# Rework of semaphore credits, one-hot id prefetch and MLP placement in the pipelined DLRM tower kernel

A Trainium2 kernel in raw Bass, reviewed for correctness before it was run.

## The reference

~~~python
import numpy as np
import jax
import jax.numpy as jnp
def _softmax(x, axis=-1):
    return jax.nn.softmax(x, axis=axis)
def _gelu(x):
    return jax.nn.gelu(x, approximate=True)
def _silu(x):
    return jax.nn.silu(x)
def _sigmoid(x):
    return jax.nn.sigmoid(x)
def _layernorm(x, axis=-1, eps=1e-05):
    m = jnp.mean(x, axis=axis, keepdims=True)
    v = jnp.var(x, axis=axis, keepdims=True)
    return (x - m) / jnp.sqrt(v + eps)
def _scatter_add(tgt, idx, src, axis=0):
    return tgt.at[idx].add(src)
def _segment_sum(src, seg, n):
    return jax.ops.segment_sum(src, seg, n)
kernel_name = 'mk_dlrm_tower_d1_rec_r8_2e50d0'
def setup_inputs(seed: int=0):
    np.random.seed(seed)
    _w = jnp.asarray
    def _rec_inputs():
        import jax
        import jax.numpy as jnp
        _tk = jax.random.key(seed)
        dense_ctx = jax.random.normal(jax.random.fold_in(_tk, 190), (2048, 16), jnp.float32)
        ids = jnp.stack([jax.random.randint(jax.random.fold_in(_tk, 200 + f), (2048,), 0, v, jnp.int32) for f, v in enumerate([1250, 12500, 1000, 1000, 1250, 1250, 1000, 1000, 1000, 125000, 12500, 12500, 1000, 12500, 1250, 12500, 1000, 1250, 1250, 1000, 12500, 1250, 1000, 12500, 1000, 12500, 1000])], axis=1)
        tbl_0 = 0.05 * jax.random.normal(jax.random.fold_in(_tk, 500 + 0), (1250, 128), jnp.float32)
        tbl_1 = 0.05 * jax.random.normal(jax.random.fold_in(_tk, 500 + 1), (12500, 128), jnp.float32)
        tbl_2 = 0.05 * jax.random.normal(jax.random.fold_in(_tk, 500 + 2), (1000, 128), jnp.float32)
        tbl_3 = 0.05 * jax.random.normal(jax.random.fold_in(_tk, 500 + 3), (1000, 128), jnp.float32)
        tbl_4 = 0.05 * jax.random.normal(jax.random.fold_in(_tk, 500 + 4), (1250, 128), jnp.float32)
        tbl_5 = 0.05 * jax.random.normal(jax.random.fold_in(_tk, 500 + 5), (1250, 128), jnp.float32)
        tbl_6 = 0.05 * jax.random.normal(jax.random.fold_in(_tk, 500 + 6), (1000, 128), jnp.float32)
        tbl_7 = 0.05 * jax.random.normal(jax.random.fold_in(_tk, 500 + 7), (1000, 128), jnp.float32)
        tbl_8 = 0.05 * jax.random.normal(jax.random.fold_in(_tk, 500 + 8), (1000, 128), jnp.float32)
        tbl_9 = 0.05 * jax.random.normal(jax.random.fold_in(_tk, 500 + 9), (125000, 128), jnp.float32)
        tbl_10 = 0.05 * jax.random.normal(jax.random.fold_in(_tk, 500 + 10), (12500, 128), jnp.float32)
        tbl_11 = 0.05 * jax.random.normal(jax.random.fold_in(_tk, 500 + 11), (12500, 128), jnp.float32)
        tbl_12 = 0.05 * jax.random.normal(jax.random.fold_in(_tk, 500 + 12), (1000, 128), jnp.float32)
        tbl_13 = 0.05 * jax.random.normal(jax.random.fold_in(_tk, 500 + 13), (12500, 128), jnp.float32)
        tbl_14 = 0.05 * jax.random.normal(jax.random.fold_in(_tk, 500 + 14), (1250, 128), jnp.float32)
        tbl_15 = 0.05 * jax.random.normal(jax.random.fold_in(_tk, 500 + 15), (12500, 128), jnp.float32)
        tbl_16 = 0.05 * jax.random.normal(jax.random.fold_in(_tk, 500 + 16), (1000, 128), jnp.float32)
        tbl_17 = 0.05 * jax.random.normal(jax.random.fold_in(_tk, 500 + 17), (1250, 128), jnp.float32)
        tbl_18 = 0.05 * jax.random.normal(jax.random.fold_in(_tk, 500 + 18), (1250, 128), jnp.float32)
        tbl_19 = 0.05 * jax.random.normal(jax.random.fold_in(_tk, 500 + 19), (1000, 128), jnp.float32)
        tbl_20 = 0.05 * jax.random.normal(jax.random.fold_in(_tk, 500 + 20), (12500, 128), jnp.float32)
        tbl_21 = 0.05 * jax.random.normal(jax.random.fold_in(_tk, 500 + 21), (1250, 128), jnp.float32)
        tbl_22 = 0.05 * jax.random.normal(jax.random.fold_in(_tk, 500 + 22), (1000, 128), jnp.float32)
        tbl_23 = 0.05 * jax.random.normal(jax.random.fold_in(_tk, 500 + 23), (12500, 128), jnp.float32)
        tbl_24 = 0.05 * jax.random.normal(jax.random.fold_in(_tk, 500 + 24), (1000, 128), jnp.float32)
        tbl_25 = 0.05 * jax.random.normal(jax.random.fold_in(_tk, 500 + 25), (12500, 128), jnp.float32)
        tbl_26 = 0.05 * jax.random.normal(jax.random.fold_in(_tk, 500 + 26), (1000, 128), jnp.float32)
        _rk = jax.random.fold_in(_tk, 7)
        W_top1 = 0.0521996 * jax.random.normal(jax.random.fold_in(_tk, 801), (367, 512), jnp.float32)
        W_top2 = 0.0441942 * jax.random.normal(jax.random.fold_in(_tk, 802), (512, 256), jnp.float32)
        W_top3 = 0.0625 * jax.random.normal(jax.random.fold_in(_tk, 803), (256, 1), jnp.float32)
        b_top1 = jnp.zeros((512,), jnp.float32)
        b_top2 = jnp.zeros((256,), jnp.float32)
        return (dense_ctx, ids, tbl_0, tbl_1, tbl_2, tbl_3, tbl_4, tbl_5, tbl_6, tbl_7, tbl_8, tbl_9, tbl_10, tbl_11, tbl_12, tbl_13, tbl_14, tbl_15, tbl_16, tbl_17, tbl_18, tbl_19, tbl_20, tbl_21, tbl_22, tbl_23, tbl_24, tbl_25, tbl_26, W_top1, b_top1, W_top2, b_top2, W_top3)
    dense_ctx, ids, tbl_0, tbl_1, tbl_2, tbl_3, tbl_4, tbl_5, tbl_6, tbl_7, tbl_8, tbl_9, tbl_10, tbl_11, tbl_12, tbl_13, tbl_14, tbl_15, tbl_16, tbl_17, tbl_18, tbl_19, tbl_20, tbl_21, tbl_22, tbl_23, tbl_24, tbl_25, tbl_26, W_top1, b_top1, W_top2, b_top2, W_top3 = _rec_inputs()
    def _L0_rec_setup():
        import jax, jax.numpy as jnp
        import numpy as np
        def _tri_indices(num_feas):
            return np.array([i * num_feas + j for j in range(1, num_feas) for i in range(j)], dtype=np.int32)
        key = jax.random.key(seed)
        batch, num_feas, embed_dim = (2048, 27, 128)
        inputs = jax.random.normal(key, (batch, num_feas, embed_dim), dtype=jnp.float32)
        return {'inputs': inputs, 'num_feas': num_feas}
    _L0_rec_all = _L0_rec_setup()
    _L0_rec_in = {k: v for k, v in _L0_rec_all.items() if k in ()}
    del _L0_rec_all
    return {'dense_ctx': dense_ctx, 'ids': ids, 'tbl_0': tbl_0, 'tbl_1': tbl_1, 'tbl_2': tbl_2, 'tbl_3': tbl_3, 'tbl_4': tbl_4, 'tbl_5': tbl_5, 'tbl_6': tbl_6, 'tbl_7': tbl_7, 'tbl_8': tbl_8, 'tbl_9': tbl_9, 'tbl_10': tbl_10, 'tbl_11': tbl_11, 'tbl_12': tbl_12, 'tbl_13': tbl_13, 'tbl_14': tbl_14, 'tbl_15': tbl_15, 'tbl_16': tbl_16, 'tbl_17': tbl_17, 'tbl_18': tbl_18, 'tbl_19': tbl_19, 'tbl_20': tbl_20, 'tbl_21': tbl_21, 'tbl_22': tbl_22, 'tbl_23': tbl_23, 'tbl_24': tbl_24, 'tbl_25': tbl_25, 'tbl_26': tbl_26, 'W_top1': W_top1, 'b_top1': b_top1, 'W_top2': W_top2, 'b_top2': b_top2, 'W_top3': W_top3}
def reference(dense_ctx, ids, tbl_0, tbl_1, tbl_2, tbl_3, tbl_4, tbl_5, tbl_6, tbl_7, tbl_8, tbl_9, tbl_10, tbl_11, tbl_12, tbl_13, tbl_14, tbl_15, tbl_16, tbl_17, tbl_18, tbl_19, tbl_20, tbl_21, tbl_22, tbl_23, tbl_24, tbl_25, tbl_26, W_top1, b_top1, W_top2, b_top2, W_top3):
    import jax
    import jax.numpy as jnp
    def _L0_rec_ref(inputs, num_feas):
        import jax, jax.numpy as jnp
        import numpy as np
        def _tri_indices(num_feas):
            return np.array([i * num_feas + j for j in range(1, num_feas) for i in range(j)], dtype=np.int32)
        dot = jnp.einsum('bnd,bmd->bnm', inputs, inputs)
        idx = jnp.asarray(_tri_indices(num_feas))
        flat = dot.reshape(inputs.shape[0], num_feas * num_feas)
        return flat[:, idx]
    e = jnp.stack([tbl_0[ids[:, 0]], tbl_1[ids[:, 1]], tbl_2[ids[:, 2]], tbl_3[ids[:, 3]], tbl_4[ids[:, 4]], tbl_5[ids[:, 5]], tbl_6[ids[:, 6]], tbl_7[ids[:, 7]], tbl_8[ids[:, 8]], tbl_9[ids[:, 9]], tbl_10[ids[:, 10]], tbl_11[ids[:, 11]], tbl_12[ids[:, 12]], tbl_13[ids[:, 13]], tbl_14[ids[:, 14]], tbl_15[ids[:, 15]], tbl_16[ids[:, 16]], tbl_17[ids[:, 17]], tbl_18[ids[:, 18]], tbl_19[ids[:, 19]], tbl_20[ids[:, 20]], tbl_21[ids[:, 21]], tbl_22[ids[:, 22]], tbl_23[ids[:, 23]], tbl_24[ids[:, 24]], tbl_25[ids[:, 25]], tbl_26[ids[:, 26]]], axis=1)
    z = _L0_rec_ref(e, 27)
    z = z.reshape(z.shape[0], -1)
    h = jnp.concatenate([z, dense_ctx], axis=1)
    h = jnp.maximum(h @ W_top1 + b_top1, 0.0)
    h = jnp.maximum(h @ W_top2 + b_top2, 0.0)
    y = h @ W_top3
    return y
_drawn_inputs = setup_inputs
def setup_inputs(seed=0):
    import zlib
    import numpy as np
    out = dict(_drawn_inputs(seed))
    spreads = {'b_top1': (0.0, 0.1), 'b_top2': (0.0, 0.1)}
    factors = {}
    for name, (base, spread) in spreads.items():
        noise = np.random.default_rng([zlib.crc32(name.encode()), seed]).standard_normal(out[name].shape)
        drawn = base * np.exp(spread * noise) if base else spread * noise
        out[name] = jnp.asarray(drawn.astype(out[name].dtype))
    for name, factor in factors.items():
        out[name] = (out[name] * factor).astype(out[name].dtype)
    return out
~~~

## The kernel before

This version passed the check below.

~~~python
import concourse.bass as bass
from concourse import mybir
from contextlib import ExitStack
P = 128
BATCH, D = 2048, 128
FEATURES = 27
DENSE = 16
SIZES = [1250, 12500, 1000, 1000, 1250, 1250, 1000, 1000, 1000, 125000, 12500, 12500, 1000, 12500, 1250,
         12500, 1000, 1250, 1250, 1000, 12500, 1250, 1000, 12500, 1000, 12500, 1000]
ONEHOT = [2, 3, 6, 7, 8, 12, 16, 19]
GATHERED = [f for f in range(FEATURES) if f not in ONEHOT]
SLOTS = GATHERED + ONEHOT
NG, NO = len(GATHERED), len(ONEHOT)
BLK = 256
BLOCKS = BATCH // BLK
TILES = BLK // P
QUAD = 4
NQ = BLK // QUAD
PAD = P // QUAD
VOCAB = 1000
CHUNKS = 8
VP = VOCAB // CHUNKS
HALF = CHUNKS // 2
GROUPS = [range(a, min(a + 4, NG)) for a in range(0, NG, 4)]
NGR = len(GROUPS)
PAIRS_OH = NO // 2
LEAD_UNITS = PAIRS_OH
BLOCK_UNITS = TILES * NGR + PAIRS_OH
QUADS_BANK = 4
UNIT_BANKS = 2
UNIT_Q = QUADS_BANK * UNIT_BANKS
UNITS = NQ // UNIT_Q
UNITS_TILE = UNITS // TILES
SQ = FEATURES * FEATURES
H1, H2 = 512, 256
M1, M2 = H1 // P, H2 // P
MLP_STEPS = M1 + M2 + 1
STRIDE = FEATURES + 1
KMAX = 13
I_CHUNKS = [(0, 9), (9, 18), (18, 26)]
DENSE_HALF = DENSE // 2
DENSE_AT = 9 * KMAX
FAR_AT = 8 * KMAX
K_ROWS = [DENSE_AT + DENSE_HALF, DENSE_AT + DENSE_HALF, FAR_AT + 13]
def onehot_unit(v):
    return NGR + v if v < 2 else 2 * NGR + v
def tile_unit(q, last):
    return q * (NGR + (0 if last else 2))
def build(nc, ids_gather, ids_onehot, dense, tables, w1, b1, w2, b2, w3, y):
    f32, f32r, i32 = mybir.dt.float32, mybir.dt.float32r, mybir.dt.int32
    ALU = mybir.AluOpType
    ACT = mybir.ActivationFunctionType
    dots_dram = nc.dram_tensor("dots_dram", (BLOCKS, SQ, QUAD, NQ), f32).ap()
    with ExitStack() as ctx:
        def sb(name, shape, dt):
            return ctx.enter_context(nc.sbuf_tensor(name, shape, dt))
        def pb(name, shape):
            return ctx.enter_context(nc.psum_tensor(name, shape, f32))
        def sem(name):
            return ctx.enter_context(nc.semaphore(name))
        tab_hi = sb("tab_hi", [P, NO, CHUNKS, D], f32r)
        tab_lo = sb("tab_lo", [P, NO, CHUNKS, D], f32r)
        emb = sb("emb", [P, 2, BLK, PAD], f32)
        rows = sb("rows", [P, TILES, NG, D], f32)
        idx = sb("idx", [P, 2 * TILES, NG], i32)
        idb = sb("idb", [P, 4, BLK], i32)
        mask = sb("mask", [P, 2, HALF, BLK], f32r)
        dots = sb("dots", [P, 2, FEATURES, NQ], f32)
        zT = sb("zT", [P, 2, 3, BLK], f32)
        w1_sb = sb("w1_sb", [P, 3, H1], f32)
        w2_sb = sb("w2_sb", [P, M1, H2], f32)
        w3_sb = sb("w3_sb", [P, M2], f32)
        b1_sb = sb("b1_sb", [P, M1], f32)
        b2_sb = sb("b2_sb", [P, M2], f32)
        h1 = sb("h1", [P, M1, BLK], f32)
        h2 = sb("h2", [P, M2, BLK], f32)
        y_sb = sb("y_sb", [1, 2, BLK], f32)
        ident = sb("ident", [P, P], f32)
        cmp_i = sb("cmp_i", [P, CHUNKS], i32)
        cmp = sb("cmp", [P, CHUNKS], f32)
        staged = emb[0:VP, 1, :, :].rearrange("p a s -> p (a s)").rearrange(
            "p (f n) -> p f n", f=NO)
        emb_ps = pb("emb_ps", [P, 2, 512])
        dots_ps = pb("dots_ps", [P, 2, UNIT_BANKS, 512])
        mlp_ps = pb("mlp_ps", [P, 2, 512])
        table_in = [sem(f"table_in{f}") for f in range(NO)]
        idx_in = [sem(f"idx_in{k}") for k in range(2 * TILES)]
        idb_in = [sem(f"idb_in{k}") for k in range(4)]
        weights_in = sem("weights_in")
        gathered = [[sem(f"gathered{q}_{g}") for g in range(NGR)] for q in range(TILES)]
        ident_zeroed = sem("ident_zeroed")
        ident_ready = sem("ident_ready")
        cmp_iota = sem("cmp_iota")
        cmp_ready = sem("cmp_ready")
        hi_ready = sem("hi_ready")
        lo_ready = sem("lo_ready")
        pads_zero = sem("pads_zero")
        mask_ready = sem("mask_ready")
        mask_used = sem("mask_used")
        tile_full = sem("tile_full")
        emb_ps_empty = sem("emb_ps_empty")
        dots_ps_full = sem("dots_ps_full")
        dots_ps_empty = sem("dots_ps_empty")
        mlp_ps_full = sem("mlp_ps_full")
        mlp_ps_empty = sem("mlp_ps_empty")
        dots_out = [sem(f"dots_out{k}") for k in range(2)]
        z_in = [sem(f"z_in{k}") for k in range(2)]
        y_out = [sem(f"y_out{k}") for k in range(2)]
        block = ctx.enter_context(nc.Block())
        def unit0(b):
            return LEAD_UNITS + BLOCK_UNITS * b
        def run_blocks(engine, step):
            step(0, 0, 0)
            with engine.Fori(0, BLOCKS // 2 - 1) as pair:
                step(2 * pair + 1, 1, pair)
                step(2 * pair + 2, 0, pair + 1)
            step(BLOCKS - 1, 1, BLOCKS // 2 - 1)
        def is_int(x, v):
            return isinstance(x, int) and x == v
        @block.sync
        def _(sp):
            def load_idx(b, parity, nth):
                for q in range(TILES):
                    k = parity * TILES + q
                    sp.dma_start(idx[:, k, :], ids_gather[:, bass.ds((b * TILES + q) * NG, NG)]
                                 ).then_inc(idx_in[k], 16)
            def load_idb(b, f):
                sp.dma_start(idb[:, f % 4, :],
                             ids_onehot[f:f + 1, bass.ds(b * BLK, BLK)].broadcast_to([P, BLK])
                             ).then_inc(idb_in[f % 4], 16)
            def store_y(b, parity):
                sp.wait_ge(mlp_ps_empty, MLP_STEPS * b + MLP_STEPS)
                sp.dma_start(y[0:1, bass.ds(b * BLK, BLK)], y_sb[0:1, parity, :]).then_inc(y_out[parity], 16)
            load_idx(0, 0, 0)
            for f in range(4):
                load_idb(0, f)
            for f in range(NO):
                for a, z in ((0, 112), (112, VP)):
                    sp.dma_start(staged[a:z, f, :],
                                 tables[ONEHOT[f]].rearrange("(p c) d -> p (c d)", c=CHUNKS)[a:z, :]
                                 ).then_inc(table_in[f], 16)
            row = 0
            for c in range(3):
                sp.dma_start(w1_sb[0:K_ROWS[c], c, :], w1[row:row + K_ROWS[c], :]).then_inc(weights_in, 16)
                row += K_ROWS[c]
            sp.dma_start(w2_sb[:, :, :], w2.rearrange("(m p) n -> p m n", p=P)).then_inc(weights_in, 16)
            sp.dma_start(w3_sb[:, :], w3).then_inc(weights_in, 16)
            sp.dma_start(b1_sb[:, :], b1).then_inc(weights_in, 16)
            sp.dma_start(b2_sb[:, :], b2).then_inc(weights_in, 16)
            for f in range(4, NO):
                sp.wait_ge(mask_ready, 2 * (f - 4) + 2)
                load_idb(0, f)
            def step(b, parity, nth):
                last = is_int(b, BLOCKS - 1)
                if not last:
                    if not is_int(b, 0):
                        sp.wait_ge(tile_full, TILES * NGR * b)
                    load_idx(b + 1, 1 - parity, nth)
                    for f in range(NO):
                        sp.wait_ge(mask_ready, 2 * (NO * (b + 1) + f - 4) + 2)
                        load_idb(b + 1, f)
                if not is_int(b, 0):
                    store_y(b - 1, 1 - parity)
                sp.wait_ge(dots_ps_empty, UNITS * b + UNITS)
                square = dots_dram[bass.ds(b, 1), :, :, :].rearrange(
                    "o (i j) s g -> (o i) j s g", j=FEATURES)
                for s in range(QUAD):
                    sp.dma_start(square[:, :, s, :], dots[PAD * s:PAD * s + FEATURES, parity, :, :]
                                 ).then_inc(dots_out[parity], 16)
                if not is_int(b, 0):
                    sp.wait_ge(mlp_ps_full, MLP_STEPS * (b - 1))
                sp.wait_ge(dots_out[parity], 16 * QUAD * (nth + 1))
                flat = dots_dram[bass.ds(b, 1), 0:STRIDE * 26, :, :].rearrange(
                    "o (i c) s g -> (o i) c (s g)", c=STRIDE)
                for c, (a, z) in enumerate(I_CHUNKS):
                    sp.dma_start(zT[0:(z - a) * KMAX, parity, c, :], flat[a:z, 1:KMAX + 1, :]
                                 ).then_inc(z_in[parity], 16)
                sp.dma_start(zT[FAR_AT:FAR_AT + 13, parity, 2, :], flat[0:13, KMAX + 1, :]
                             ).then_inc(z_in[parity], 16)
                for c in range(2):
                    sp.dma_start(zT[DENSE_AT:DENSE_AT + DENSE_HALF, parity, c, :],
                                 dense[c * DENSE_HALF:(c + 1) * DENSE_HALF, bass.ds(b * BLK, BLK)]
                                 ).then_inc(z_in[parity], 16)
            run_blocks(sp, step)
            store_y(BLOCKS - 1, 1)
            for k in range(2):
                sp.wait_ge(y_out[k], 16 * (BLOCKS // 2))
        @block.gpsimd
        def _(pool):
            nc.gpsimd.iota(cmp_i[:, :], pattern=[[1, CHUNKS]], base=0, channel_multiplier=CHUNKS
                           ).then_inc(cmp_iota, 1)
            nc.gpsimd.memset(ident[:, :], 0.0).then_inc(ident_zeroed, 1)
            pool.wait_ge(ident_zeroed, 1)
            nc.gpsimd.affine_select(out=ident[:, :], in_=ident[:, :], compare_op=ALU.not_equal, fill=1.0,
                                    base=0, pattern=[[-1, P]], channel_multiplier=1).then_inc(ident_ready, 1)
            groups_read = pool.alloc_register("groups_read")
            idx_count = [pool.alloc_register(f"idx_count{k}") for k in range(2)]
            for reg in [groups_read] + idx_count:
                pool.reg_mov(reg, 0)
            def step(b, parity, nth):
                pool.reg_add(idx_count[parity], idx_count[parity], 16)
                for q in range(TILES):
                    k = parity * TILES + q
                    for g, group in enumerate(GROUPS):
                        if not is_int(b, 0):
                            pool.reg_add(groups_read, groups_read, 1)
                        pool.wait_ge(ident_ready, 1)
                        if g == 0:
                            pool.wait_ge(idx_in[k], idx_count[parity])
                        if not is_int(b, 0):
                            pool.wait_ge(tile_full, groups_read)
                        for r in group:
                            nc.gpsimd.indirect_dma_start(
                                rows[:, q, r, :], None, tables[GATHERED[r]][:, :],
                                bass.IndirectOffsetOnAxis(idx[:, k, r:r + 1], 0)).then_inc(gathered[q][g], 16)
            run_blocks(pool, step)
        @block.scalar
        def _(act):
            for f in range(NO):
                act.wait_ge(table_in[f], 32)
                nc.scalar.copy(tab_hi[0:VP, f, :, :], staged[:, f, :].rearrange("p (c d) -> p c d", c=CHUNKS)
                               ).then_inc(hi_ready, 1)
            def empty_onehot(b, offset, v, parity):
                act.wait_ge(mask_used, 2 * (NO * b + 2 * v + 2))
                nc.scalar.copy(emb[:, parity, :, NG + 2 * v:NG + 2 * v + 2],
                               emb_ps[:, offset % 2, :].rearrange("p (k b) -> p b k", k=2)
                               ).then_inc(emb_ps_empty, 1)
            def empty_tile(b, parity, q, last):
                for g, group in enumerate(GROUPS):
                    offset = tile_unit(q, last) + g
                    act.wait_ge(tile_full, TILES * NGR * b + NGR * q + g + 1)
                    k = len(group)
                    nc.scalar.copy(emb[:, parity, q * P:(q + 1) * P, group[0]:group[0] + k],
                                   emb_ps[:, offset % 2, 0:k * P].rearrange("p (k b) -> p b k", k=k)
                                   ).then_inc(emb_ps_empty, 1)
            def relu(b, m):
                act.wait_ge(mlp_ps_full, MLP_STEPS * b + m // 2 * 2 + 2)
                if m < M1:
                    out, bias, at = h1[:, m, :], b1_sb[:, m:m + 1], m
                else:
                    out, bias, at = h2[:, m - M1, :], b2_sb[:, m - M1:m - M1 + 1], m - M1
                nc.scalar.activation(out, mlp_ps[:, at // 2, at % 2 * BLK:(at % 2 + 1) * BLK], ACT.Relu,
                                     bias=bias).then_inc(mlp_ps_empty, 1)
            def empty_y(b, parity):
                act.wait_ge(mlp_ps_full, MLP_STEPS * b + MLP_STEPS)
                nc.scalar.copy(y_sb[0:1, parity, :].rearrange("p (g s) -> p g s", s=QUAD),
                               mlp_ps[0:1, 1, 0:BLK].rearrange("p (s g) -> p g s", s=QUAD)
                               ).then_inc(mlp_ps_empty, 1)
            for v in range(PAIRS_OH):
                empty_onehot(0, v, v, 0)
            act.wait_ge(weights_in, 16 * 7)
            act.wait_ge(pads_zero, 1)
            def step(b, parity, nth):
                first, last = is_int(b, 0), is_int(b, BLOCKS - 1)
                empty_tile(b, parity, 0, last)
                if not last:
                    empty_onehot(b + 1, onehot_unit(0), 0, 1 - parity)
                if not first:
                    for m in range(M1 + M2):
                        relu(b - 1, m)
                if not last:
                    empty_onehot(b + 1, onehot_unit(1), 1, 1 - parity)
                if not first:
                    if parity == 1:
                        act.wait_ge(y_out[0], 16 * nth)
                    else:
                        act.wait_ge(y_out[1], 16 * (nth - 1))
                    empty_y(b - 1, 1 - parity)
                empty_tile(b, parity, 1, last)
                if not last:
                    for v in (2, 3):
                        empty_onehot(b + 1, onehot_unit(v), v, 1 - parity)
            run_blocks(act, step)
            for m in range(M1 + M2):
                relu(BLOCKS - 1, m)
            act.wait_ge(y_out[1], 16 * (BLOCKS // 2 - 1))
            empty_y(BLOCKS - 1, 1)
        @block.vector
        def _(dve):
            nc.vector.memset(emb[:, 0, :, FEATURES:PAD], 0.0)
            dve.wait_ge(cmp_iota, 1)
            nc.vector.tensor_copy(cmp[:, :], cmp_i[:, :]).then_inc(cmp_ready, 1)
            dve.wait_ge(cmp_ready, 1)
            def masks(b, f, ids_before):
                dve.wait_ge(idb_in[f % 4], 16 * (ids_before + 1))
                for h in range(2):
                    n = 2 * (NO * b + f) + h
                    if not (isinstance(n, int) and n < 2):
                        dve.wait_ge(mask_used, n - 1)
                    for c in range(HALF):
                        at = h * HALF + c
                        made = nc.vector.tensor_scalar(mask[0:VP, h, c, :], idb[0:VP, f % 4, :],
                                                       cmp[0:VP, at:at + 1], None, ALU.is_equal)
                    made.then_inc(mask_ready, 1)
            for f in range(NO):
                dve.wait_ge(hi_ready, f + 1)
                nc.vector.tensor_tensor(
                    tab_lo[0:VP, f, :, :].rearrange("p c d -> p (c d)"), staged[:, f, :],
                    tab_hi[0:VP, f, :, :].rearrange("p c d -> p (c d)").bitcast(f32),
                    ALU.subtract).then_inc(lo_ready, 1)
                masks(0, f, f // 4)
            dve.wait_ge(lo_ready, NO)
            nc.vector.memset(emb[:, 1, :, FEATURES:PAD], 0.0).then_inc(pads_zero, 1)
            def step(b, parity, nth):
                last = is_int(b, BLOCKS - 1)
                if not is_int(b, 0):
                    dve.wait_ge(dots_out[parity], 16 * QUAD * nth)
                for u in range(UNITS):
                    if not last:
                        masks(b + 1, u, (b + 1) * (NO // 4) + u // 4)
                    dve.wait_ge(dots_ps_full, UNITS * b + u + 1)
                    for s in range(QUAD):
                        a, z = PAD * s, PAD * s + FEATURES
                        src = dots_ps[a:z, u % 2, :, 0:QUADS_BANK * QUAD * FEATURES].rearrange(
                            "p a (c t j) -> p a c t j", c=QUADS_BANK, t=QUAD)[:, :, :, s, :]
                        dst = dots[a:z, parity, :, u * UNIT_Q:(u + 1) * UNIT_Q].rearrange(
                            "p j (a c) -> p a c j", a=UNIT_BANKS)
                        taken = nc.vector.tensor_copy(dst, src)
                    taken.then_inc(dots_ps_empty, 1)
            run_blocks(dve, step)
        @block.tensor
        def _(pe):
            def onehot(b, f, n, offset):
                if f % 2 == 0 and not (isinstance(n, int) and n < 2):
                    pe.wait_ge(emb_ps_empty, n - 1)
                out = emb_ps[:, offset % 2, f % 2 * BLK:(f % 2 + 1) * BLK]
                for h in range(2):
                    pe.wait_ge(mask_ready, 2 * (NO * b + f) + h + 1)
                    for c in range(HALF):
                        at = h * HALF + c
                        nc.tensor.matmul(out, tab_hi[0:VP, f, at, :], mask[0:VP, h, c, :],
                                         start=(at == 0), stop=False)
                        done = nc.tensor.matmul(out, tab_lo[0:VP, f, at, :], mask[0:VP, h, c, :],
                                                start=False, stop=(at == CHUNKS - 1))
                    done.then_inc(mask_used, 1)
            def tile(b, q, nth, last):
                for g, group in enumerate(GROUPS):
                    offset = tile_unit(q, last) + g
                    pe.wait_ge(emb_ps_empty, unit0(b) + offset - 1)
                    pe.wait_ge(gathered[q][g], 16 * len(group) * (b + 1))
                    for i, r in enumerate(group):
                        done = nc.tensor.transpose(emb_ps[:, offset % 2, i * P:(i + 1) * P], rows[:, q, r, :],
                                                   ident[:, :])
                    done.then_inc(tile_full, 1)
            def dot_unit(b, parity, u):
                n = UNITS * b + u
                if not (isinstance(n, int) and n < 2):
                    pe.wait_ge(dots_ps_empty, n - 1)
                for i in range(UNIT_Q):
                    at = (u * UNIT_Q + i) * QUAD
                    col = i % QUADS_BANK * QUAD * FEATURES
                    done = nc.tensor.matmul(
                        dots_ps[:, u % 2, i // QUADS_BANK, col:col + QUAD * FEATURES].rearrange(
                            "p (t j) -> p t j", t=QUAD),
                        emb[:, parity, at:at + QUAD, :], emb[:, parity, at:at + QUAD, 0:FEATURES],
                        start=True, stop=True)
                done.then_inc(dots_ps_full, 1)
            def layer1(b, parity, nth):
                pe.wait_ge(z_in[parity], 16 * 6 * (nth + 1))
                pe.wait_ge(mlp_ps_empty, MLP_STEPS * b)
                for m in range(M1):
                    for c in range(3):
                        done = nc.tensor.matmul(mlp_ps[:, m // 2, m % 2 * BLK:(m % 2 + 1) * BLK],
                                                w1_sb[0:K_ROWS[c], c, m * P:(m + 1) * P],
                                                zT[0:K_ROWS[c], parity, c, :], start=(c == 0), stop=(c == 2))
                    done.then_inc(mlp_ps_full, 1)
            def layer2(b):
                pe.wait_ge(mlp_ps_empty, MLP_STEPS * b + M1)
                for m in range(M2):
                    for c in range(M1):
                        done = nc.tensor.matmul(mlp_ps[:, 0, m * BLK:(m + 1) * BLK],
                                                w2_sb[:, c, m * P:(m + 1) * P], h1[:, c, :],
                                                start=(c == 0), stop=(c == M1 - 1))
                    done.then_inc(mlp_ps_full, 1)
            def layer3(b):
                pe.wait_ge(mlp_ps_empty, MLP_STEPS * b + M1 + M2)
                for c in range(M2):
                    done = nc.tensor.matmul(mlp_ps[0:1, 1, 0:BLK], w3_sb[:, c:c + 1], h2[:, c, :],
                                            start=(c == 0), stop=(c == M2 - 1))
                done.then_inc(mlp_ps_full, 1)
            for f in range(NO):
                pe.wait_ge(lo_ready, f + 1)
                onehot(0, f, f // 2, f // 2)
            pe.wait_ge(ident_ready, 1)
            pe.wait_ge(weights_in, 16 * 7)
            pe.wait_ge(pads_zero, 1)
            def step(b, parity, nth):
                first, last = is_int(b, 0), is_int(b, BLOCKS - 1)
                for q in range(TILES):
                    tile(b, q, nth, last)
                    pe.wait_ge(emb_ps_empty, unit0(b) + tile_unit(q, last) + NGR)
                    for i in range(UNITS_TILE):
                        u = q * UNITS_TILE + i
                        dot_unit(b, parity, u)
                        if not last:
                            v = u // 2
                            onehot(b + 1, u, unit0(b) + onehot_unit(v), onehot_unit(v))
                        if not first and q == 0:
                            if i == 1:
                                layer1(b - 1, 1 - parity, nth - (1 if parity == 0 else 0))
                            if i == 2:
                                layer2(b - 1)
                            if i == 3:
                                layer3(b - 1)
            run_blocks(pe, step)
            layer1(BLOCKS - 1, 1, BLOCKS // 2 - 1)
            layer2(BLOCKS - 1)
            layer3(BLOCKS - 1)
def pair_column(a, c):
    i, j = min(a, c), max(a, c)
    return j * (j - 1) // 2 + i
def layer1_rows():
    pairs = FEATURES * (FEATURES - 1) // 2
    def pair(row):
        return pair_column(SLOTS[row // FEATURES], SLOTS[row % FEATURES])
    order = []
    for c, (a, z) in enumerate(I_CHUNKS):
        order += [pair(STRIDE * i + k) for i in range(a, z) for k in range(1, KMAX + 1)]
        if c < 2:
            order += [pairs + c * DENSE_HALF + i for i in range(DENSE_HALF)]
    order += [pair(STRIDE * i + KMAX + 1) for i in range(13)]
    return order
def kernel(**inputs):
    import numpy as _np
    import concourse.bacc as _bacc
    from concourse import mybir as _mybir
    from concourse.bass_utils import run_bass_kernel_spmd as _run
    nc = _bacc.Bacc("TRN2", target_bir_lowering=False, num_devices=1)
    ids = _np.asarray(inputs["ids"])
    arrays = {
        "ids_gather": ids.reshape(BATCH // P, P, FEATURES)[:, :, GATHERED].transpose(1, 0, 2).reshape(P, -1),
        "ids_onehot": ids[:, ONEHOT].T,
        "dense": _np.asarray(inputs["dense_ctx"]).reshape(BLOCKS, NQ, QUAD, DENSE).transpose(
            3, 0, 2, 1).reshape(DENSE, BATCH),
        "w1": _np.asarray(inputs["W_top1"])[layer1_rows(), :],
        "b1": _np.asarray(inputs["b_top1"]).reshape(M1, P).T,
        "w2": _np.asarray(inputs["W_top2"]),
        "b2": _np.asarray(inputs["b_top2"]).reshape(M2, P).T,
        "w3": _np.asarray(inputs["W_top3"]).reshape(M2, P).T,
    }
    for f in range(FEATURES):
        arrays[f"tbl_{f}"] = _np.asarray(inputs[f"tbl_{f}"])
    arrays = {k: _np.ascontiguousarray(v) for k, v in arrays.items()}
    aps = {k: nc.dram_tensor(k, v.shape, _mybir.dt.from_np(v.dtype), kind="ExternalInput").ap()
           for k, v in arrays.items()}
    y = nc.dram_tensor("y", (1, BATCH), _mybir.dt.float32, kind="ExternalOutput").ap()
    build(nc, aps["ids_gather"], aps["ids_onehot"], aps["dense"], [aps[f"tbl_{f}"] for f in range(FEATURES)],
          aps["w1"], aps["b1"], aps["w2"], aps["b2"], aps["w3"], y)
    r = _run(nc, [arrays], core_ids=[0])
    return r.results[0]["y"].reshape(BATCH, 1)
~~~

## The change

The change spreads the previous block's MLP over both tiles of the current block, so that TensorE and ScalarE interleave its layers with the dot products and evacuations. It prefetches the first four one-hot id rows of the next block a step earlier, and pads `ids_onehot` by one block so that the last prefetch stays in bounds. Buffer reuse of `dots` and `y_sb` is signalled by two counters that SyncE raises, `dots_stored` and `y_stored`. These counters and `mlp_ps_empty` start with a credit, so that wait values are simple functions of the block number.

~~~diff
--- before.py
+++ after.py
@@ -104,8 +104,11 @@
         mlp_ps_full = sem("mlp_ps_full")
         mlp_ps_empty = sem("mlp_ps_empty")
         dots_out = [sem(f"dots_out{k}") for k in range(2)]
         z_in = [sem(f"z_in{k}") for k in range(2)]
+        MLP_CREDIT, DOTS_CREDIT, Y_CREDIT = MLP_STEPS, 1, 2
+        dots_stored = sem("dots_stored")
+        y_stored = sem("y_stored")
         y_out = [sem(f"y_out{k}") for k in range(2)]
         block = ctx.enter_context(nc.Block())
         def unit0(b):
             return LEAD_UNITS + BLOCK_UNITS * b
@@ -118,8 +121,10 @@
         def is_int(x, v):
             return isinstance(x, int) and x == v
         @block.sync
         def _(sp):
+            sp.sem_inc(dots_stored, DOTS_CREDIT)
+            sp.sem_inc(y_stored, Y_CREDIT)
             def load_idx(b, parity, nth):
                 for q in range(TILES):
                     k = parity * TILES + q
                     sp.dma_start(idx[:, k, :], ids_gather[:, bass.ds((b * TILES + q) * NG, NG)]
@@ -128,9 +133,9 @@
                 sp.dma_start(idb[:, f % 4, :],
                              ids_onehot[f:f + 1, bass.ds(b * BLK, BLK)].broadcast_to([P, BLK])
                              ).then_inc(idb_in[f % 4], 16)
             def store_y(b, parity):
-                sp.wait_ge(mlp_ps_empty, MLP_STEPS * b + MLP_STEPS)
+                sp.wait_ge(mlp_ps_empty, MLP_CREDIT + MLP_STEPS * (b + 1))
                 sp.dma_start(y[0:1, bass.ds(b * BLK, BLK)], y_sb[0:1, parity, :]).then_inc(y_out[parity], 16)
             load_idx(0, 0, 0)
             for f in range(4):
                 load_idb(0, f)
@@ -146,20 +151,20 @@
             sp.dma_start(w2_sb[:, :, :], w2.rearrange("(m p) n -> p m n", p=P)).then_inc(weights_in, 16)
             sp.dma_start(w3_sb[:, :], w3).then_inc(weights_in, 16)
             sp.dma_start(b1_sb[:, :], b1).then_inc(weights_in, 16)
             sp.dma_start(b2_sb[:, :], b2).then_inc(weights_in, 16)
-            for f in range(4, NO):
+            for f in range(4, NO + 4):
                 sp.wait_ge(mask_ready, 2 * (f - 4) + 2)
-                load_idb(0, f)
+                load_idb(f // NO, f % NO)
             def step(b, parity, nth):
                 last = is_int(b, BLOCKS - 1)
                 if not last:
                     if not is_int(b, 0):
                         sp.wait_ge(tile_full, TILES * NGR * b)
                     load_idx(b + 1, 1 - parity, nth)
-                    for f in range(NO):
+                    for f in range(4, NO + 4):
                         sp.wait_ge(mask_ready, 2 * (NO * (b + 1) + f - 4) + 2)
-                        load_idb(b + 1, f)
+                        load_idb(b + 1 + f // NO, f % NO)
                 if not is_int(b, 0):
                     store_y(b - 1, 1 - parity)
                 sp.wait_ge(dots_ps_empty, UNITS * b + UNITS)
                 square = dots_dram[bass.ds(b, 1), :, :, :].rearrange(
@@ -167,10 +172,14 @@
                 for s in range(QUAD):
                     sp.dma_start(square[:, :, s, :], dots[PAD * s:PAD * s + FEATURES, parity, :, :]
                                  ).then_inc(dots_out[parity], 16)
                 if not is_int(b, 0):
-                    sp.wait_ge(mlp_ps_full, MLP_STEPS * (b - 1))
+                    sp.wait_ge(mlp_ps_empty, MLP_STEPS * b)
                 sp.wait_ge(dots_out[parity], 16 * QUAD * (nth + 1))
+                sp.sem_inc(dots_stored, 1)
+                if not is_int(b, 0):
+                    sp.wait_ge(y_out[1 - parity], 16 * (nth + (1 if parity == 1 else 0)))
+                    sp.sem_inc(y_stored, 1)
                 flat = dots_dram[bass.ds(b, 1), 0:STRIDE * 26, :, :].rearrange(
                     "o (i c) s g -> (o i) c (s g)", c=STRIDE)
                 for c, (a, z) in enumerate(I_CHUNKS):
                     sp.dma_start(zT[0:(z - a) * KMAX, parity, c, :], flat[a:z, 1:KMAX + 1, :]
@@ -215,8 +224,9 @@
                                 bass.IndirectOffsetOnAxis(idx[:, k, r:r + 1], 0)).then_inc(gathered[q][g], 16)
             run_blocks(pool, step)
         @block.scalar
         def _(act):
+            act.sem_inc(mlp_ps_empty, MLP_CREDIT)
             for f in range(NO):
                 act.wait_ge(table_in[f], 32)
                 nc.scalar.copy(tab_hi[0:VP, f, :, :], staged[:, f, :].rearrange("p (c d) -> p c d", c=CHUNKS)
                                ).then_inc(hi_ready, 1)
@@ -254,27 +264,28 @@
                 first, last = is_int(b, 0), is_int(b, BLOCKS - 1)
                 empty_tile(b, parity, 0, last)
                 if not last:
                     empty_onehot(b + 1, onehot_unit(0), 0, 1 - parity)
-                if not first:
-                    for m in range(M1 + M2):
-                        relu(b - 1, m)
                 if not last:
                     empty_onehot(b + 1, onehot_unit(1), 1, 1 - parity)
                 if not first:
-                    if parity == 1:
-                        act.wait_ge(y_out[0], 16 * nth)
-                    else:
-                        act.wait_ge(y_out[1], 16 * (nth - 1))
+                    for m in range(M1):
+                        relu(b - 1, m)
+                empty_tile(b, parity, 1, last)
+                if not first:
+                    for m in range(M1, M1 + M2):
+                        relu(b - 1, m)
+                if not last:
+                    empty_onehot(b + 1, onehot_unit(2), 2, 1 - parity)
+                if not first:
+                    act.wait_ge(y_stored, b)
                     empty_y(b - 1, 1 - parity)
-                empty_tile(b, parity, 1, last)
                 if not last:
-                    for v in (2, 3):
-                        empty_onehot(b + 1, onehot_unit(v), v, 1 - parity)
+                    empty_onehot(b + 1, onehot_unit(3), 3, 1 - parity)
             run_blocks(act, step)
             for m in range(M1 + M2):
                 relu(BLOCKS - 1, m)
-            act.wait_ge(y_out[1], 16 * (BLOCKS // 2 - 1))
+            act.wait_ge(y_stored, BLOCKS)
             empty_y(BLOCKS - 1, 1)
         @block.vector
         def _(dve):
             nc.vector.memset(emb[:, 0, :, FEATURES:PAD], 0.0)
@@ -303,9 +314,9 @@
             nc.vector.memset(emb[:, 1, :, FEATURES:PAD], 0.0).then_inc(pads_zero, 1)
             def step(b, parity, nth):
                 last = is_int(b, BLOCKS - 1)
                 if not is_int(b, 0):
-                    dve.wait_ge(dots_out[parity], 16 * QUAD * nth)
+                    dve.wait_ge(dots_stored, b)
                 for u in range(UNITS):
                     if not last:
                         masks(b + 1, u, (b + 1) * (NO // 4) + u // 4)
                     dve.wait_ge(dots_ps_full, UNITS * b + u + 1)
@@ -356,25 +367,25 @@
                         start=True, stop=True)
                 done.then_inc(dots_ps_full, 1)
             def layer1(b, parity, nth):
                 pe.wait_ge(z_in[parity], 16 * 6 * (nth + 1))
-                pe.wait_ge(mlp_ps_empty, MLP_STEPS * b)
+                pe.wait_ge(mlp_ps_empty, MLP_CREDIT + MLP_STEPS * b)
                 for m in range(M1):
                     for c in range(3):
                         done = nc.tensor.matmul(mlp_ps[:, m // 2, m % 2 * BLK:(m % 2 + 1) * BLK],
                                                 w1_sb[0:K_ROWS[c], c, m * P:(m + 1) * P],
                                                 zT[0:K_ROWS[c], parity, c, :], start=(c == 0), stop=(c == 2))
                     done.then_inc(mlp_ps_full, 1)
             def layer2(b):
-                pe.wait_ge(mlp_ps_empty, MLP_STEPS * b + M1)
+                pe.wait_ge(mlp_ps_empty, MLP_CREDIT + MLP_STEPS * b + M1)
                 for m in range(M2):
                     for c in range(M1):
                         done = nc.tensor.matmul(mlp_ps[:, 0, m * BLK:(m + 1) * BLK],
                                                 w2_sb[:, c, m * P:(m + 1) * P], h1[:, c, :],
                                                 start=(c == 0), stop=(c == M1 - 1))
                     done.then_inc(mlp_ps_full, 1)
             def layer3(b):
-                pe.wait_ge(mlp_ps_empty, MLP_STEPS * b + M1 + M2)
+                pe.wait_ge(mlp_ps_empty, MLP_CREDIT + MLP_STEPS * b + M1 + M2)
                 for c in range(M2):
                     done = nc.tensor.matmul(mlp_ps[0:1, 1, 0:BLK], w3_sb[:, c:c + 1], h2[:, c, :],
                                             start=(c == 0), stop=(c == M2 - 1))
                 done.then_inc(mlp_ps_full, 1)
@@ -394,14 +405,14 @@
                         dot_unit(b, parity, u)
                         if not last:
                             v = u // 2
                             onehot(b + 1, u, unit0(b) + onehot_unit(v), onehot_unit(v))
-                        if not first and q == 0:
-                            if i == 1:
+                        if not first:
+                            if u == 3:
                                 layer1(b - 1, 1 - parity, nth - (1 if parity == 0 else 0))
-                            if i == 2:
+                            if u == 4:
                                 layer2(b - 1)
-                            if i == 3:
+                            if u == 5:
                                 layer3(b - 1)
             run_blocks(pe, step)
             layer1(BLOCKS - 1, 1, BLOCKS // 2 - 1)
             layer2(BLOCKS - 1)
@@ -428,9 +439,9 @@
     nc = _bacc.Bacc("TRN2", target_bir_lowering=False, num_devices=1)
     ids = _np.asarray(inputs["ids"])
     arrays = {
         "ids_gather": ids.reshape(BATCH // P, P, FEATURES)[:, :, GATHERED].transpose(1, 0, 2).reshape(P, -1),
-        "ids_onehot": ids[:, ONEHOT].T,
+        "ids_onehot": _np.concatenate([ids[:, ONEHOT].T, ids[:BLK, ONEHOT].T], axis=1),
         "dense": _np.asarray(inputs["dense_ctx"]).reshape(BLOCKS, NQ, QUAD, DENSE).transpose(
             3, 0, 2, 1).reshape(DENSE, BATCH),
         "w1": _np.asarray(inputs["W_top1"])[layer1_rows(), :],
         "b1": _np.asarray(inputs["b_top1"]).reshape(M1, P).T,
~~~

## The check

The check is the build for the chip, then a run in the instruction-level simulator with its race detector on. The run must end, and the outputs must be finite and agree with the reference within bounds. The ways it can end:

A. it passes
B. a data race: two accesses to the same memory (SBUF, PSUM or DRAM) that nothing orders, a PSUM bank conflict among them
C. a semaphore race: a wait that different increments can meet, or an increment or clear that is not ordered with a wait and can change what the wait sees
D. deadlock or hang: instructions wait on each other for ever, whether the build finds the cycle, the simulator stops, or the run times out
E. NaN or inf turns up in an output or on the way
F. wrong values: finite, but they differ from the reference by more than the check allows
G. a read of memory that was never written or still holds another tile's data, or an access out of bounds
H. the build refuses the kernel: no space, an operand or instruction that the hardware rules do not allow, or a check of the builder such as low-precision accumulation
I. the chip stops the program with an error

## The review, before the run

Constants used below: BLOCKS = 8, UNITS = 8, NGR = 5, MLP_STEPS = 7, BLOCK_UNITS = 14. The steps run b = 0, then 1..6 in the loop, then 7.

**`mlp_ps_empty` with a credit of 7.** ScalarE raises it first, and seven evacuations per block follow.
- `layer1(b)` waits for 7+7b, `layer2` for +4 and `layer3` for +6. All are the old values plus 7.
- The last `store_y(7)` waits for 63, and the final value is 7+56 = 63.
- No relu can run before `layer1(0)` has passed its wait for 7, so the credit is causally first.
- The `zT` guard `sp.wait_ge(mlp_ps_empty, MLP_STEPS * b)` means blocks up to b-2 are emptied. `store_y(b-1)` in the same step already waited for 7+7b.

**`dots_stored`.** It starts at 1 and gains one per SyncE step, after the `dots_out` wait. VectorE in step b overwrites the buffer of block b-2. After SyncE step b-2 the value is 1+(b-1) = b, which matches `dve.wait_ge(dots_stored, b)`. Step 1 is met by the credit alone.

**`y_stored`.** It starts at 2 and gains one per confirmed store. `empty_y(b-1)` overwrites the row of block b-3. Stores 0..b-3 give 2+(b-2) = b, which is the wait. The final wait for 8 needs stores 0..5, the last of them in SyncE step 6. The guard on `y_out[1 - parity]` counts nth+1 stores for parity 1 and nth for parity 0. At b = 7 that is 64 on `y_out[0]`, for blocks 0, 2, 4 and 6.

**Id ring.**
- The prologue loads block 0 rows 4..7, then block 1 rows 0..3. Step b loads rows 4..7 of b+1, then rows 0..3 of b+2.
- Each slot `f % 4` is refilled only after both halves of its last mask are made. For f = 8 the wait is 2·(8(b+1)+4)+2, which covers `masks(b+1, 4)`.
- VectorE's `16 * (ids_before + 1)`, with 2b+f//4 earlier loads, still matches. Only one load per slot semaphore is in flight.
- At b = 6 block 8 is read, columns 2048..2303 of 2304. The last `mask_ready` wait is 128, which is the total.

**ScalarE order against PSUM slots.** TensorE fills units 0–4, 5, 6, 7–11, 12, 13. ScalarE empties tile 0, pairs 0 and 1, tile 1, pair 2, pair 3, which is the same order. The relus and `empty_y` are interleaved without moving any of these.

**Deadlock.**
- `layer1` is issued at u = 3, after `onehot(b+1, 3)`. ScalarE empties pair 1, then runs four relus, then tile 1. TensorE's third group of tile 1 needs the first one emptied, which sits behind relus whose input is already issued.
- `layer2` at u = 4 needs those four relus. `layer3` at u = 5 needs relus 4 and 5, which follow tile 1.
- Pair 2 needs `onehot(b+1, 5)`, issued before `layer3`.
- SyncE now waits for `masks(b+1, 7)` before `store_y(b-1)`. That mask needs TensorE past both halves of `onehot(b+1, 6)`. Nothing there waits on SyncE's later work in step b: `z_in` comes from step b-1, and `y_stored` ≥ b from step b-2.
- In step 7 the tile 1 offset is 5 and the pairs are absent, and the order still agrees.

**MLP banks.** Relus 0 and 1 read bank 0 while `layer1` fills bank 1. `layer2` reuses bank 0 after four relus. `layer3` writes bank 1 while bank 0 has been read. The next `layer1` waits for all seven. No two engines meet in a bank.

**Values and layouts.** Weights, row order, `zT` rows and dtypes are untouched. The padded ids are never compared.

**Least trusted places.** The four block-8 id loads issued in step 6 are never waited for. They write memory that nobody reads, and they start after the last wait on their semaphores, so no conflict follows. The other place is `sem_inc` by 7 or 2, the 7 on a semaphore that engine instructions also raise. The Trainium skill's main page, "Trainium Kernel Development and Optimization", gives 1 as the compute increment, so a builder refusal is conceivable. These are sequencer additions, however, and they are ordered first.

A 80%, B 4%, C 6%, D 4%, E 0.5%, F 1.5%, G 1%, H 2.5%, I 0.5%

Forecast: A

## The result

The version failed with a semaphore race.

~~~text
SemaphoreRace: The program ends on core 0 but no engine of the core is ordered after these semaphore increments. Wait for each on core 0 before the program ends (a plain Pool drain also waits for Pool's own DMAs):
  semaphore $112 idb_in0: SP (I-412) (incremented it to 272)
  semaphore $113 idb_in1: SP (I-424) (incremented it to 272)
  semaphore $114 idb_in2: SP (I-436) (incremented it to 272)
  semaphore $115 idb_in3: SP (I-448) (incremented it to 272)
~~~

## The repair

A later version passed the same check. Against the failing version:

~~~diff
--- before.py
+++ after.py
@@ -194,6 +194,8 @@
             store_y(BLOCKS - 1, 1)
             for k in range(2):
                 sp.wait_ge(y_out[k], 16 * (BLOCKS // 2))
+            for k in range(4):
+                sp.wait_ge(idb_in[k], 16 * (2 * BLOCKS + 1))
         @block.gpsimd
         def _(pool):
             nc.gpsimd.iota(cmp_i[:, :], pattern=[[1, CHUNKS]], base=0, channel_multiplier=CHUNKS
~~~

## Why

**The fault.** The four prefetch loads issued in step 6 for a block that does not exist raise `idb_in0` to `idb_in3`, and nothing waits for that last increment.

**Counting the increments.** `load_idb` raises `idb_in[f % 4]` by 16 per load.
- The first four loads in SyncE's code cover block 0, rows 0..3: one per slot.
- The prologue loop `for f in range(4, NO + 4):` adds block 0 rows 4..7 and block 1 rows 0..3: two more per slot, three in all.
- Each step that is not last runs the same range with `load_idb(b + 1 + f // NO, f % NO)`: two per slot. Steps 0..6 make seven such steps, so 14 per slot.

The total is 17 loads per slot, and 17 · 16 = 272. This is the value in the message: `idb_in0: SP (I-412) (incremented it to 272)`, and likewise for the other three. The seventeenth is the second load per slot in step 6, where `b + 1 + f // NO` is 8 for f = 8..11. Those are the columns that the padding of `ids_onehot` was added for.

**Counting the waits.** The only waits on these semaphores are VectorE's `dve.wait_ge(idb_in[f % 4], 16 * (ids_before + 1))`. The last masks are made in step 6 for block 7. For u = 4..7, `(b + 1) * (NO // 4) + u // 4` gives 14 + 1 = 15, so the highest wait is 16 · 16 = 256. Step 7 makes no masks. The step from 256 to 272 is therefore met by no wait on any engine.

SyncE's closing waits are on `y_out` only. Those concern other DMAs, and here their completion does not show that the four loads have completed. So no engine is ordered after the four increments when the program ends, which is what the tool states.

The version before the change issued two loads per block and slot, 16 in all. Its count ended at 256, which VectorE did wait for. The earlier prefetch added the extra load without adding a consumer. Steps 1..6 come from a `Fori`, where `b` is not a Python int, so `is_int` cannot single out step 6 and drop its prefetch.

**The repair.** SyncE waits at its end with `sp.wait_ge(idb_in[k], 16 * (2 * BLOCKS + 1))`, which is 16 · 17 = 272, for all four slots. This cures the ordering: SyncE cannot finish before the four loads have completed in full. It does not remove the useless loads of block 8. Peeling step 6 out of the loop so that it skips them would be another way (not run).

The repair touches nothing else. The credits, `dots_stored`, `y_stored`, the moved MLP layers, the new ScalarE order and the padded ids are all in the version that passed the same check. Apart from the padding, which serves the surplus loads alone, they had nothing to do with this failure.

**Not settled.** The output does not say when the four loads landed relative to the end of the program. It says only that nothing orders the two.

## On a chip

The results would probably be unharmed: by the code, the four loads write `idb` rows that no later mask reads, and SyncE still goes through its whole step 7, the last store and its closing waits after it issues them. Nothing guarantees that they have landed when the program ends. The DMA skill page asks that a DMA's semaphore be 0 at first use, so a late increment could upset a following run, but nothing shown settles whether that can happen.

## The review in hindsight

The review found the exact loads and then dismissed them: "The four block-8 id loads issued in step 6 are never waited for. They write memory that nobody reads, and they start after the last wait on their semaphores, so no conflict follows." The facts in that passage are right. What was assumed unchecked is that an increment matters only if it disturbs a wait or a reader; the end of the program was not treated as something that must be ordered after every DMA.

The code gave a hint before any run. SyncE closes with `sp.wait_ge(y_out[k], 16 * (BLOCKS // 2))`, which serves to hold the program open for its last store. In the version before, the `idb_in` total of 256 equalled VectorE's highest wait. The review matched VectorE's waits and the refill waits, and noted that `mask_ready` ends at its total of 128, but did not set the final `idb_in` total of 272 beside the highest wait of 256.

So it named the cause, gave C 6% and chose A. Its other doubt, `sem_inc` by 7 or 2, was harmless: the repaired version keeps both and passes.

## What to carry to other kernels

When a prefetch is moved earlier in a loop, compare, for each DMA semaphore, the final total of increments with the highest value that any engine waits for. A surplus load that nothing waits for, as here, fails this check even if its data is dead, if no engine is ordered after its completion when the program ends. Padding an input to keep the last prefetch in bounds is a sign that such a load exists: drop it, or wait for it at the end of an engine's program.
